# A change to a kernel

A Trainium2 kernel in raw Bass. Each change is traced through the code before it is run; then its result is given, and at the end why.

## The inputs

The reference program's inputs, by name, type and shape:

~~~text
x: float32 [32, 128, 128]
cond_512: float32 [32, 64]
itok_BxS_0_999: int32 [32, 128]
itok_BxS_0_4: int32 [32, 128]
cond_64: float32 [32, 64]
fside_Bx32_0: float32 [32, 32]
mask_BxS_ik0: int32 [32, 128]
L0_cond_k_aff_w: float32 [128, 64]
L0_cond_k_aff_b: float32 [128]
L0_cond_k_w: float32 [128, 128]
L0_cond_k_b: float32 [128]
L0_cond_o_aff_w: float32 [128, 64]
L0_cond_o_aff_b: float32 [128]
L0_cond_o_w: float32 [128, 128]
L0_cond_o_b: float32 [128]
L0_ffn_sim_matrix: float32 [128, 16]
L0_ffn_gates: float32 [16]
L0_ffn_q_proj: float32 [16, 128, 128]
L0_ffn_k_proj: float32 [16, 128, 128]
L0_ffn_v_proj: float32 [16, 128, 128]
L0_ffn_o_proj: float32 [16, 128, 128]
L1_cond_pw_g: float32 [125, 128]
L1_cond_pw_b: float32 [125, 128]
L1_cond_cp_g: float32 [5, 128]
L1_cond_cp_b: float32 [5, 128]
L1_cond_tm_g: float32 [5, 128]
L1_cond_tm_b: float32 [5, 128]
L1_cond_ms_g: float32 [3, 128]
L1_cond_ms_b: float32 [3, 128]
L1_cond_mem_W1: float32 [64, 128]
L1_cond_mem_b1: float32 [128]
L1_cond_mem_W2: float32 [128, 128]
L1_cond_mem_b2: float32 [128]
L1_cond_mem_g: float32 [128]
L1_cond_mem_be: float32 [128]
L1_cond_noi_W1: float32 [64, 128]
L1_cond_noi_b1: float32 [128]
L1_cond_noi_W2: float32 [128, 128]
L1_cond_noi_b2: float32 [128]
L1_cond_noi_g: float32 [128]
L1_cond_noi_be: float32 [128]
L1_cond_res_W1: float32 [32, 128]
L1_cond_res_b1: float32 [128]
L1_cond_res_W2: float32 [128, 128]
L1_cond_res_b2: float32 [128]
L1_cond_res_g: float32 [128]
L1_cond_res_be: float32 [128]
L1_cond_int_W1: float32 [768, 128]
L1_cond_int_b1: float32 [128]
L1_cond_int_W2: float32 [128, 128]
L1_cond_int_b2: float32 [128]
L1_cond_int_g: float32 [128]
L1_cond_int_be: float32 [128]
L1_cond_aw: float32 [6]
L1_ffn_router_w: float32 [8, 128]
L1_ffn_w_gate: float32 [8, 256, 128]
L1_ffn_w_up: float32 [8, 256, 128]
L1_ffn_w_down: float32 [8, 128, 256]
~~~

## The kernel

This version passes the check below. Parts that the changes do not touch are left out, as marked.

~~~python
from contextlib import ExitStack
import concourse.bass as bass
from concourse import mybir
F32 = mybir.dt.float32
F32R = mybir.dt.float32r
I32 = mybir.dt.int32
U32 = mybir.dt.uint32
ALU = mybir.AluOpType
ACT = mybir.ActivationFunctionType
AX = mybir.AxisListType.X
P = 128
NBATCH = 32
NTOK = NBATCH * P
TILES = 4
BLK = TILES * P
NBLK = NTOK // BLK
HEADS = 16
HD = P // HEADS
E0 = 16
E1 = 8
HID = 256
GROUP = NBLK // 2
EXPERT_ROWS = GROUP * BLK
MTILES = 2 * GROUP * BLK // P + E1 - 1
SORTED_ROWS = E1 * EXPERT_ROWS + (E1 - 1) * P
# ... lines 26 to 32 stand in the diff
NZ0 = NBLK * E0
class Signal:
    def __init__(self, sem, *names):
        self.sem, self.names, self.n = sem, names, 0
        self.place = {name: k for k, name in enumerate(names)}
    def at(self, b, name):
        return self.sem, b * len(self.names) + self.place[name] + 1
    def up(self, b, name):
        self.n += 1
        assert self.at(b, name)[1] == self.n, (name, b, self.n)
        return self.sem, 1
class Once:
    def __init__(self, engine):
        self.engine, self.reached = engine, {}
    def wait_ge(self, sem, value):
        if value > self.reached.get(id(sem), 0):
            self.engine.wait_ge(sem, value)
            self.reached[id(sem)] = value
def view(ap, offset, dims):
    return bass.AP(ap.tensor, ap.offset + offset, [list(ap.ap[0])] + dims)
def bc(ap, n):
    return ap.unsqueeze(2).broadcast_to([P, TILES, n])
def across(ap, n):
    return ap.unsqueeze(1).broadcast_to([P, TILES, n])
def col(j):
    return slice(j * P, (j + 1) * P)
def tiles_of(ap):
    return ap.rearrange("p (t f) -> p t f", t=TILES)
def numbered(*stems):
    out = []
    for s in stems:
        out += [s] if isinstance(s, str) else [f"{s[0]}{k}" for k in range(s[1])]
    return out
# ... lines 66 to 73 stand in the diff
    0, 1, 2, 3, 3, 4, 6, 7, 8, 9, 9, 11, 12, 13, 14)
COND_AT = (117, 124, 131, 138, 148, 158, 168, 178)
MLP, PARTS = 109, 130
TILES_AT = (154, 194)
ADD_A, ADD_B = 14, MTILES + 4
FIRST, END = XS, TILES_AT[1] + MTILES + 8
def build_program(nc, ins, out):
    with ExitStack() as ctx:
        build(nc, ins, out, ctx)
def build(nc, ins, out, ctx):
    def semaphore(name):
        return ctx.enter_context(nc.semaphore(name))
    def signal(name, *steps):
        return Signal(semaphore(name), *steps)
    def whole(name, shape, dt=F32):
        return ctx.enter_context(nc.sbuf_tensor(name, shape, dt))[:]
    region = {name: nc.bump_sbuf(4 * words)[0] for name, words in
              (("heads", 11712), ("projections", 14976), ("outputs", 9296))}
    at_word, end_word = {}, {"heads": 11712, "projections": 14976, "outputs": 9296}
    def placed(where, layer, name, shape, dt=F32):
        words = 1
        for n in shape[1:]:
# ... lines 96 to 101 left out
    def at(where, layer, name, shape, dt=F32):
        return placed(where, layer, name, shape, dt)[0]
# ... lines 104 to 119 left out
    zh = [whole(f"zh{k}", [P, BLK], F32R) for k in range(RING)]
    zl = [whole(f"zl{k}", [P, BLK], F32R) for k in range(RING)]
    wT = [whole(f"wT{k}", [LO + E0, BLK], F32R) for k in range(2)]
    style = whole("style", [P, 2, NBATCH])
    norms = whole("norms", [P, 80])
    H, J, O = "heads", "projections", "outputs"
    wqkv = [at(J, 0, f"wqkv{h}", [P, E0, 3, P], F32R) for h in ("hi", "lo")]
    x0T = several(3, J, 0, "x0T", [P, BLK])
    lg = at(J, 0, "lg", [P, TILES, E0 + 1])
    rt = at(J, 0, "rt", [P, TILES, 8, E0])
    rs = at(J, 0, "rs", [P, 8, TILES])
# ... lines 131 to 229 left out
    before = at(H, 1, "before", [P, TILES, E1])
# ... lines 231 to 260 left out
    pw_loaded = [semaphore(f"pw_loaded{k}") for k in range(NBLK)]
    rows_zeroed = [semaphore(f"rows_zeroed{k}") for k in range(2)]
    rows_written = [semaphore(f"rows_written{k}") for k in range(NBLK)]
# ... lines 264 to 269 left out
                                              "sig", "awmax", "awless", "awinv", "aw", "sel"))
    setup_act = signal("setup_act", "tanh", "awexp")
    zeroed = signal("zeroed", "whl0", "whl1", "row")
    weight_hi = signal("weight_hi", "w")
    weight_lo = signal("weight_lo", "w")
    keys_act = signal("keys_act", *numbered(("x", 4), ("k", 4), "kk0", "kk1", "kd0", "kd1", "dbl0", "dbl1", "mirror", "exp"))
    keys_pe = signal("keys_pe", "keys", "turned")
    keys_dve = signal("keys_dve", *numbered("p0", "s0", "p1", "s1", "p2", "s2", "p3", "s3", "top", "less", "total",
                                            "inverse"))
    av_made = signal("av_made", "av")
    av_made_dve = signal("av_made_dve", "av")
    vals_dve = signal("vals_dve", *numbered(("r", 16), "scaled"))
    outs_pe = signal("outs_pe", "turned", "outs")
    outs_act = signal("outs_act", *numbered(("s", 4), ("x", 4)))
    route_act = signal("route_act", "square", "exp", "hi", "wT")
    route_pe = signal("route_pe", "logits", "turned")
    route_dve = signal("route_dve", *numbered(
        "lg", "floor", "seed", "a0", "b0", "y0", "a1", "b1", "y1", "a2", "b2", "y2", "unit", "log",
        ("top", 4), ("idx", 4), "none", "gate", "pick", "first", "second", "less", "both", "put", "mask", "weigh",
        "sum", "inv", "w", "lo"))
    spread_made = signal("spread_made", "z")
    z_made = signal("z_made", "z")
# ... lines 292 to 297 stand in the diff
    out_pe = signal("out_pe", *numbered(("g", 16)))
    out_dve = signal("out_dve", *OUT_STEPS)
    cond_pe = signal("cond_pe", "first", "second", "turned", "base", "bias")
    cond_dve = signal("cond_dve", *numbered(("w", 6), "wx0", "wx", ("o", 3), ("bn", 3), ("ag", 3), "eps", "seed",
                                            ("n", 9), ("z", 3), "base", ("t", 6), "bias", ("hi", 4),
                                            ("tmp", 4), ("lo", 4), "marks", "filled"))
    cond_act = signal("cond_act", *numbered(("h", 3), ("T", 3)))
    tab_zeroed = signal("tab_zeroed", "tabT")
    ff_hi, ff_lo_dve, ff_lo = signal("ff_hi", "w"), signal("ff_lo_dve", "w"), signal("ff_lo", "w")
    norm_dve = signal("norm_dve", *["n1" + n for n in NORM], *["n2" + n for n in NORM])
    pn_pool = signal("pn_pool", "scaled", "shifted")
    feat_pe = signal("feat_pe", "t1", "t2", "tab2", "tab1", "t0", "tab0", "mixed", "h2")
    feat_act = signal("feat_act", *numbered("f1", "f2", "f0", ("s", 4)))
    feat_dve = signal("feat_dve", "onehot", "g2", "g1", "g0", "h2")
    norm3_dve = signal("norm3_dve", *NORM)
    y_pe = signal("y_pe", "turned", "router", "rank")
    y_act = signal("y_act", "y", "tanh")
    rows_pool = signal("rows_pool", "dest", "scaled", "second", "first")
    pick_dve = signal("pick_dve", *numbered("rl", ("top", 4), ("idx", 4), "diff", "pick", "chosen", "marks", "w0", "w1",
                                            "before", "places", "place", "filled", "pos"))
    map_dve = signal("map_dve", "counts", "tiles", "reset", "sum", "first", "reached", "expert", "starts", "start",
                     "tile", "row0", "row", "e")
# ... lines 320 to 329 left out
    def block_at(g, offset, width=1):
        b, k = divmod(g - offset, 16)
        return (b, k) if 0 <= b < NBLK and k < width else (-1, 0)
    def due(g, offset, stage_of):
        b, _ = block_at(g, offset)
        if b >= 0:
            stage_of(b)
# ... lines 337 to 344 left out
    def z_used(n):
        return projected.at(n, "z")
# ... lines 347 to 362 left out
    w_parts = [(0, 3 * P * e, 3 * P) for e in range(E0)] + [(1, 4 * P * k, 4 * P) for k in range(4)]
    w_flat = [[h.rearrange("p e i h -> p (e i h)") for h in wqkv], [h.rearrange("p e h -> p (e h)") for h in wo]]
    w_src = [ins["w_qkv"], ins["w_o"]]
    def part1(n):
        return w_raw[:, n, 1, :], wff[:, n, 0, :], wff[:, n, 1, :]
    block = ctx.enter_context(nc.Block())
    @block.tensor
    def _(e):
        w = Once(e)
        def turn(dst, src):
            return e.transpose(dst, src, ident)
        def setup():
            w.wait_ge(loaded["p64"], 16)
            for i in range(2):
                ins_ = e.matmul(bank[6][:, 32 * i:32 * i + 32], p64[:, 128 * i:128 * i + 128], p64[:, 256:288],
                                start=True, stop=True)
            ins_.then_inc(*setup_pe.up(0, "style"))
            w.wait_ge(*setup_dve.at(0, "squares"))
            for i in range(2):
                e.matmul(bank[6][:, 64 + 32 * i:96 + 32 * i], sq_w[:, i, :], sq_style[:, i, :], start=True, stop=True)
            w.wait_ge(loaded["const"], 16)
# ... lines 384 to 390 stand in the diff
            w.wait_ge(*keys_act.at(b, "x3"))
            e.matmul(bank[7], kwT, xsT, start=True, stop=True).then_inc(*keys_pe.up(b, "keys"))
        def keys_turned(b):
            w.wait_ge(*keys_act.at(b, "k3"))
            for j in range(TILES):
# ... lines 396 to 403 stand in the diff
            for j in range(TILES):
                i = turn(bank[7][:, col(j)], osum[:, j, :])
            i.then_inc(*outs_pe.up(b, "turned"))
        def outs(b):
            w.wait_ge(*outs_act.at(b, "s3"))
            e.matmul(bank[7], owT, osT, start=True, stop=True).then_inc(*outs_pe.up(b, "outs"))
        def logits(b):
            x0 = x0T[b % 3]
            w.wait_ge(*outs_act.at(b, "x3"))
            w.wait_ge(*route_act.at(b, "square"))
            w.wait_ge(*setup_dve.at(0, "sn"))
            for j in range(TILES):
                e.matmul(bank[7][:, 32 * j:32 * j + E0], x0[:, col(j)], sn, start=True, stop=True)
                i = e.matmul(bank[7][:, 32 * j + E0:32 * j + E0 + 1], x0sq[:, col(j)], ones[:, 0:1], start=True,
                             stop=True)
# ... lines 419 to 424 stand in the diff
        def spread(n):
            b, k = divmod(n, E0)
            w.wait_ge(*setup_dve.at(0, "sel"))
            w.wait_ge(*route_act.at(b, "wT"))
            if n >= 1:
                w.wait_ge(*z_made.at(n - 1, "z"))
            e.matmul(bank[3], sel[:, k, :], wT[b % 2], start=True, stop=True).then_inc(
                *spread_made.up(n, "z"))
        def project_hi(n):
# ... lines 434 to 443 stand in the diff
            k = n % E0
# ... lines 445 to 450 stand in the diff
            if b > 0:
                w.wait_ge(*attn_dve.at(b - 1, "lo"))
            for j in range(TILES):
                i = e.matmul(bank[6][:, col(j)], qT[0][:, col(j)], qT[1][:, col(j)], start=True, stop=True)
            i.then_inc(*attn_pe.up(b, "scores"))
        def p_turned(b):
            w.wait_ge(*attn_act.at(b, "p3"))
            for j in range(TILES):
                i = turn(bank[6][:, col(j)], pexp[:, j, :])
            i.then_inc(*attn_pe.up(b, "p_turned"))
        def v_turned(b):
            w.wait_ge(*attn_act.at(b, "pT"))
            for j in range(TILES):
                i = turn(bank[6][:, col(j)], qT[2][:, col(j)])
            i.then_inc(*attn_pe.up(b, "v_turned"))
        def values(b):
            w.wait_ge(*attn_act.at(b, "vT"))
            for j in range(TILES):
                i = e.matmul(bank[6][:, col(j)], v_tok[:, j, :], pT[:, col(j)], start=True, stop=True)
            i.then_inc(*attn_pe.up(b, "values"))
        def project_out(b, k):
            j, four = k // 4, k % 4
            es = slice(4 * four, 4 * four + 4)
            ob = bank[4 + k % 2]
            w.wait_ge(*weight_lo.at(len(w_parts) - 1, "w"))
            w.wait_ge(*attn_dve.at(b, "lo"))
            if b > 0 or k > 1:
                n = 16 * b + k - 2
                w.wait_ge(*out_dve.at(n // 16, f"e{4 * (n % 16) + 3}"))
            hi, lo = oh[b % 2][:, col(j)], ol[b % 2][:, col(j)]
            e.matmul(ob, hi, wo[0][:, es, :], start=True, stop=False)
            e.matmul(ob, hi, wo[1][:, es, :], start=False, stop=False)
            e.matmul(ob, lo, wo[0][:, es, :], start=False, stop=True).then_inc(*out_pe.up(b, f"g{k}"))
        def cond_first():
            w.wait_ge(*route_act.at(NBLK - 1, "wT"))
            w.wait_ge(loaded["pm64"], 16)
            w.wait_ge(loaded["pm32"], 16)
            for i, (wt, s) in enumerate(cond_in):
                ins_ = e.matmul(bank[7][:, 32 * i:32 * i + 32], wt, s, start=True, stop=True)
            ins_.then_inc(*cond_pe.up(0, "first"))
        def cond_second():
            w.wait_ge(*cond_act.at(0, "h2"))
            for i in range(3):
                ins_ = e.matmul(bank[7][0:NBATCH, 128 * i:128 * i + 128], mlp_h[:, i, :], mlp_W2[i], start=True,
                                stop=True)
            ins_.then_inc(*cond_pe.up(0, "second"))
        def cond_turned():
            w.wait_ge(*cond_dve.at(0, "z2"))
            for i in range(3):
                ins_ = e.transpose(bank[7][:, 32 * i:32 * i + 32], mlp_o[:, i, :], ident[0:NBATCH, 0:NBATCH])
            ins_.then_inc(*cond_pe.up(0, "turned"))
        def cond_base():
            w.wait_ge(*cond_act.at(0, "T2"))
            for i in range(3):
                ins_ = e.matmul(bank[7][:, 0:NBATCH], W1[:, 2 + i, :], mlp_T[:, i, :], start=i == 0, stop=i == 2)
            ins_.then_inc(*cond_pe.up(0, "base"))
        def cond_bias():
            w.wait_ge(*cond_dve.at(0, "t5"))
            for k, i in enumerate((0, 1, 5)):
                ins_ = e.matmul(bank[7][0:LO + 8, 128:256], tabT[:, k, :], W1[:, i, :], start=k == 0, stop=k == 2)
            ins_.then_inc(*cond_pe.up(0, "bias"))
# ... lines 512 to 595 left out
            e.matmul(both, xl[t % 2], hi, start=False, stop=True).then_inc(*gated.up(t, "t"))
        def hidden_turned(t):
            w.wait_ge(*hidden.at(t, "t"))
            if t > 0:
                w.wait_ge(*h_lo.at(t - 1, "t"))
            for i in range(2):
                ins_ = turn(bank[6][:, col(i)], hp[t % 2][:, col(i)])
            ins_.then_inc(*h_turned.up(t, "t"))
        def tile_down(t):
            hi, lo = (wff[:, expert_of[t], i, 2 * HID:3 * HID] for i in range(2))
            w.wait_ge(*h_hi.at(t, "t"))
            if t > 0:
                w.wait_ge(*weighed.at(t - 1, "t"))
            to = bank[4][:, 0:P]
            for i in range(2):
                c = col(i)
                e.matmul(to, hh[t % 2][:, c], hi[:, :, c], start=i == 0, stop=False)
                e.matmul(to, hh[t % 2][:, c], lo[:, :, c], start=False, stop=False)
            w.wait_ge(*h_lo.at(t, "t"))
            for i in range(2):
                c = col(i)
                ins_ = e.matmul(to, hl[t % 2][:, c], hi[:, :, c], start=False, stop=i == 1)
# ... lines 618 to 623 stand in the diff
            due(g, TURNED, keys_turned)
            due(g, O_TURNED, values_turned)
            due(g, OUTS, outs)
            due(g, LOGITS, logits)
            due(g, WT, weights_turned)
            due(g, SCORES, scores)
# ... lines 630 to 638 stand in the diff
                spread(g + 3)
            if g == MLP:
                cond_first()
            if g == MLP + 1:
                cond_second()
            if g == MLP + 3:
                cond_turned()
            if g == MLP + 4:
                cond_base()
            if g == MLP + 5:
                cond_bias()
            t = tile_at(g, 0)
            if t >= 0:
                tile_turned(t)
            t = tile_at(g, 1)
            if t >= 0:
                tile_gate(t)
            t = tile_at(g, 2)
            if t >= 0:
                hidden_turned(t)
            t = tile_at(g, 3)
            if t >= 0:
# ... lines 661 to 673 left out
    def _(e):
# ... lines 675 to 688 left out
        def setup():
# ... lines 690 to 694 left out
            for i, b in enumerate((k_aff_b, o_aff_b)):
                ins_ = e.tensor_scalar(style[:, i, :], bank[6][:, 32 * i:32 * i + 32], b, None, ALU.add)
            ins_.then_inc(*setup_dve.up(0, "style"))
# ... lines 698 to 705 left out
            e.tensor_tensor(sn, sim, norms[:, 64:80], ALU.mult).then_inc(*setup_dve.up(0, "sn"))
            w.wait_ge(*setup_act.at(0, "tanh"))
            e.tensor_scalar(sig_gates[:, 0, :], sig_gates[:, 1, :], 0.5, 0.5, ALU.mult, ALU.add).then_inc(
                *setup_dve.up(0, "sig"))
            e.tensor_reduce(aw_tmp[:, 0, 0:1], aw_rows, AX, ALU.max).then_inc(*setup_dve.up(0, "awmax"))
            w.wait_ge(*setup_dve.at(0, "awmax"))
            e.tensor_scalar(aw_tmp[:, 1, :], aw_rows, aw_tmp[:, 0, 0:1], None, ALU.subtract).then_inc(
                *setup_dve.up(0, "awless"))
            w.wait_ge(*setup_act.at(0, "awexp"))
            e.reciprocal(aw_tmp[:, 3, 1:2], aw_tmp[:, 3, 0:1]).then_inc(*setup_dve.up(0, "awinv"))
            w.wait_ge(*setup_dve.at(0, "awinv"))
            e.tensor_scalar(aw, aw_tmp[:, 2, :], aw_tmp[:, 3, 1:2], None, ALU.mult).then_inc(*setup_dve.up(0, "aw"))
            w.wait_ge(loaded["sel"], 16)
            e.tensor_copy(sel, sel_raw.unsqueeze(2).broadcast_to([LO + E0, E0, P])).then_inc(*setup_dve.up(0, "sel"))
        def product(b, j):
            k0 = kk[:, j, 0:P]
            if j == 0:
                w.wait_ge(*keys_act.at(b, "kk1"))
                if b > 0:
                    w.wait_ge(*keys_dve.at(b - 1, "s3"))
            else:
                w.wait_ge(*keys_dve.at(b, f"s{j - 1}"))
# ... lines 728 to 733 stand in the diff
            s = sc[b % 2]
            w.wait_ge(*keys_act.at(b, "mirror"))
            if b > 0:
                w.wait_ge(*keys_dve.at(b - 1, "less"))
            e.tensor_reduce(mx, s, AX, ALU.max).then_inc(*keys_dve.up(b, "top"))
            w.wait_ge(*keys_dve.at(b, "top"))
            e.tensor_tensor(s, s, view(mx, 0, [[HEADS, TILES], [1, HEADS], [0, HEADS]]), ALU.subtract).then_inc(
                *keys_dve.up(b, "less"))
        def total(b):
            w.wait_ge(*keys_act.at(b, "exp"))
            if b > 1:
                w.wait_ge(*vals_dve.at(b - 2, "scaled"))
            e.tensor_reduce(den[b % 2], sc[b % 2], AX, ALU.add).then_inc(
                *keys_dve.up(b, "total"))
            w.wait_ge(*keys_dve.at(b, "total"))
            e.reciprocal(den[b % 2], den[b % 2]).then_inc(*keys_dve.up(b, "inverse"))
        def av_product(b, n):
            dst, p, v = av_terms(b, n)
            k = av_count(b, n)[1]
            w.wait_ge(*keys_act.at(b, "exp"))
            if n >= 4:
                w.wait_ge(*vals_dve.at(b, f"r{n - 4}"))
            e.tensor_tensor(dst, p, v, ALU.mult).then_inc(*av_made_dve.up(k, "av"))
        def add_shifts(b, n):
            j, h0 = QH * n // HEADS, QH * n % HEADS
            await_av(w, b, n)
            if b > 0:
                w.wait_ge(*outs_pe.at(b - 1, "turned"))
            e.tensor_reduce(osum[:, j, HD * h0:HD * (h0 + QH)].rearrange("p (h d) -> p h d", d=HD),
                            av[n % 4].rearrange("p (h d s) -> p h d s", s=HEADS, d=HD), AX, ALU.add).then_inc(
                *vals_dve.up(b, f"r{n}"))
        def scale_values(b):
            on = osum.rearrange("p t (h d) -> p t h d", d=HD)
            w.wait_ge(*vals_dve.at(b, "r15"))
# ... lines 768 to 777 stand in the diff
            e.tensor_copy(lg, bank[7][:, 0:128].rearrange("p (t n) -> p t n", t=TILES)[:, :, 0:E0 + 1]).then_inc(
                *s.up(b, "lg"))
            w.wait_ge(*s.at(b, "lg"))
            e.tensor_scalar(r[0], lg[:, :, E0], 1e-24, None, ALU.max).then_inc(*s.up(b, "floor"))
            w.wait_ge(*s.at(b, "floor"))
            v, a, y = r[0], r[2], r[3]
            e.tensor_scalar(y.bitcast(I32), v.bitcast(I32), -0.5, float(RSQRT_SEED), ALU.mult, ALU.add).then_inc(
                *s.up(b, "seed"))
            w.wait_ge(*s.at(b, "seed"))
            for k in range(3):
                e.scalar_tensor_tensor(out=a, in0=y, scalar=-0.5, in1=y, op0=ALU.mult, op1=ALU.mult).then_inc(
                    *s.up(b, f"a{k}"))
                w.wait_ge(*s.at(b, f"a{k}"))
                e.tensor_tensor(a, a, v, ALU.mult).then_inc(*s.up(b, f"b{k}"))
                w.wait_ge(*s.at(b, f"b{k}"))
# ... lines 793 to 799 stand in the diff
            w.wait_ge(*s.at(b, "log"))
            for j in range(TILES):
                e.max(top[:, j, :], R[0][:, j, :]).then_inc(*s.up(b, f"top{j}"))
            w.wait_ge(*s.at(b, "top3"))
            for j in range(TILES):
# ... lines 805 to 811 stand in the diff
            e.tensor_tensor(R[2], across(iota, E0), bc(r[5], E0), ALU.is_equal).then_inc(*s.up(b, "second"))
            e.scalar_tensor_tensor(out=R[4], in0=R[0], scalar=0.0, in1=bc(r[7], E0), op0=ALU.max,
                                   op1=ALU.subtract).then_inc(*s.up(b, "less"))
            w.wait_ge(*s.at(b, "second"))
            e.tensor_tensor(R[1], R[1], R[2], ALU.add).then_inc(*s.up(b, "both"))
            w.wait_ge(*s.at(b, "both"))
            e.tensor_tensor(R[1], R[1], bc(r[6], E0), ALU.mult).then_inc(*s.up(b, "put"))
            w.wait_ge(*s.at(b, "put"))
            e.scalar_tensor_tensor(out=R[1], in0=R[0], scalar=0.0, in1=R[1], op0=ALU.is_gt, op1=ALU.add).then_inc(
                *s.up(b, "mask"))
        def weigh(b):
            s = route_dve
            r = [rs[:, i, :] for i in range(8)]
            R = [rt[:, :, i, :] for i in range(8)]
            w.wait_ge(*route_act.at(b, "exp"))
            w.wait_ge(*s.at(b, "mask"))
            e.tensor_tensor(R[5], R[5], R[1], ALU.mult).then_inc(*s.up(b, "weigh"))
            w.wait_ge(*s.at(b, "weigh"))
            e.tensor_reduce(r[1], R[5], AX, ALU.add).then_inc(*s.up(b, "sum"))
            w.wait_ge(*s.at(b, "sum"))
            e.reciprocal(r[2], r[1]).then_inc(*s.up(b, "inv"))
            w.wait_ge(*s.at(b, "inv"))
            if b > 2:
                w.wait_ge(*attn_dve.at(b - 3, "w_out"))
            e.tensor_tensor(w_tok[b % 3], R[5], bc(r[2], E0), ALU.mult).then_inc(*s.up(b, "w"))
        def weights_lo(b):
            w.wait_ge(*route_act.at(b, "hi"))
            wp = whl[b % 2]
            e.tensor_tensor(wp[:, :, LO:LO + E0], w_tok[b % 3], wp[:, :, 0:E0], ALU.subtract).then_inc(
                *route_dve.up(b, "lo"))
# ... lines 842 to 848 left out
        def attention_top(b):
# ... lines 850 to 855 left out
        def attention_weights(b):
            w.wait_ge(*attn_act.at(b, "p3"))
            e.reciprocal(sm[:, 3, :], sm[:, 2, :]).then_inc(*attn_dve.up(b, "inv"))
            w.wait_ge(*attn_dve.at(b, "inv"))
            w.wait_ge(*route_dve.at(b, "w"))
            if b > 1:
                w.wait_ge(*out_dve.at(b - 2, "whole3"))
            e.tensor_tensor(w_out[b % 2], w_tok[b % 3], bc(sm[:, 3, :], E0), ALU.mult).then_inc(
                *attn_dve.up(b, "w_out"))
        def values_lo(b):
            w.wait_ge(*attn_act.at(b, "hi"))
# ... lines 867 to 870 left out
        def add_out(b, k):
            j, four = k // 4, k % 4
            acc, odd = x1[:, TILES * b + j, :], x_odd[:, j % 2, :]
            ob = bank[4 + k % 2]
            w.wait_ge(loaded["x1"], 16)
            w.wait_ge(*attn_dve.at(b, "w_out"))
            w.wait_ge(*out_pe.at(b, f"g{k}"))
            for i in range(4):
                n = 4 * four + i
                weight = w_out[b % 2][:, j, n:n + 1]
                if n == 1:
                    if j > 1 or b > 0:
                        w.wait_ge(*out_dve.at(*((b, f"whole{j - 2}") if j > 1 else (b - 1, f"whole{j + 2}"))))
                    e.tensor_scalar(odd, ob[:, col(i)], weight, None, ALU.mult).then_inc(
                        *out_dve.up(b, f"e{4 * k + i}"))
                else:
                    if n > 1:
                        w.wait_ge(*out_dve.at(b, f"e{4 * k + i - 2}"))
                    part = odd if n % 2 else acc
                    e.scalar_tensor_tensor(out=part, in0=ob[:, col(i)], scalar=weight, in1=part, op0=ALU.mult,
                                           op1=ALU.add).then_inc(*out_dve.up(b, f"e{4 * k + i}"))
            if four == 3:
                w.wait_ge(*out_dve.at(b, f"e{4 * k + 3}"))
                e.tensor_tensor(acc, acc, odd, ALU.add).then_inc(*out_dve.up(b, f"whole{j}"))
        def cond_weights():
# ... lines 896 to 900 left out
            w.wait_ge(*outs_pe.at(NBLK - 1, "outs"))
# ... lines 902 to 982 left out
        def norm_x(b):
            w.wait_ge(*outs_pe.at(NBLK - 1, "outs"))
# ... lines 985 to 1049 left out
        def place(b):
# ... lines 1051 to 1054 left out
            elif b > 0:
# ... lines 1056 to 1115 left out
            e.tensor_tensor(dest[t % 4], xs[t % XS_RING][:, P:P + 1], pad_rows[:, t:t + 1], ALU.max).then_inc(
                *dest_made.up(t, "t"))
        def hide(t):
            w.wait_ge(*silued.at(t, "t"))
            if t > 1:
                w.wait_ge(*h_turned.at(t - 2, "t"))
            e.tensor_tensor(hp[t % 2], sg[t % 2], bank[1 + t % 2][:, HID:2 * HID], ALU.mult).then_inc(
                *hidden.up(t, "t"))
        def hidden_rest(t):
            w.wait_ge(*h_hi.at(t, "t"))
            if t > 1:
                w.wait_ge(*downed.at(t - 2, "t"))
            e.tensor_tensor(hl[t % 2], bank[6][:, 0:HID], hh[t % 2].bitcast(F32), ALU.subtract).then_inc(
                *h_lo.up(t, "t"))
        def add_result(b):
            rows = slice(TILES * b, TILES * (b + 1))
            w.wait_ge(parts_loaded[b % GROUP], 32 * (b // GROUP + 1))
            for i, step in enumerate(("first", "second")):
                e.tensor_tensor(x1[:, rows, :], x1[:, rows, :], parts[b % GROUP][:, i, :, :], ALU.add).then_inc(
                    *x_added.up(b, step))
                w.wait_ge(*x_added.at(b, step))
        setup()
# ... lines 1138 to 1146 stand in the diff
            if b >= 0:
                for n in (2 * k, 2 * k + 1):
                    if av_on_dve(b, n):
# ... lines 1150 to 1164 stand in the diff
                cond_norm()
            if g == MLP + 4:
                cond_base()
            if g == MLP + 5:
                cond_tables()
            t = tile_at(g, 0)
            if t >= 0:
                tile_rest(t)
                tile_dest(t)
            t = tile_at(g, 1)
            if t >= 0:
                hide(t)
            t = tile_at(g, 2)
            if t >= 0:
                hidden_rest(t)
            cond_due(g, H2, second_bias)
            cond_due(g, NORM3, norm_out)
            cond_due(g, ROUTER, choose)
            cond_due(g, RANK, place)
            cond_due(g, NORM1, norm_x)
            cond_due(g, F1, one_hot)
            cond_due(g, NORM2, norm_pn)
# ... lines 1187 to 1201 left out
    def _(e):
# ... lines 1203 to 1216 left out
        def inputs_scaled(b):
# ... lines 1218 to 1221 left out
            for j in range(TILES):
                c = TILES * b + j
                e.activation(xsT[:, col(j)], xT[b % 2][:, col(j)], ACT.Copy, bias=0.0,
                             scale=style[:, 0, c:c + 1]).then_inc(*keys_act.up(b, f"x{j}"))
        def keys_out(b):
            w.wait_ge(*keys_pe.at(b, "keys"))
            w.wait_ge(*setup_dve.at(0, "n8"))
            for j in range(TILES):
                c = TILES * b + j
                e.activation(kT[:, col(j)], bank[7][:, col(j)], ACT.Identity, scale=demod[0][:, c:c + 1],
                             bias=k_b).then_inc(*keys_act.up(b, f"k{j}"))
        def keys_copied(b):
# ... lines 1234 to 1236 left out
            for i, width in enumerate((P, P // 2)):
                e.activation(kk[:, :, i * P:i * P + width], banks4[7][:, :, 0:width], ACT.Copy).then_inc(
                    *keys_act.up(b, f"kk{i}"))
# ... lines 1240 to 1243 left out
            for i in range(2):
                e.activation(kd[b % 2][:, :, :, HEADS * i:HEADS * (i + 1)],
                             bank[7].rearrange("p (t h d) -> p t d h", t=TILES, d=HD), ACT.Copy).then_inc(
                    *keys_act.up(b, f"kd{i}"))
        def mirror(b):
            s = sc[b % 2]
            w.wait_ge(*keys_dve.at(b, "s3"))
            if b > 0:
                w.wait_ge(*keys_act.at(b - 1, "mirror"))
            for i in range(2):
                e.activation(dbl[:, :, HEADS * i:HEADS * (i + 1), :], s[:, :, :, 1:8], ACT.Copy).then_inc(
                    *keys_act.up(b, f"dbl{i}"))
            w.wait_ge(*keys_act.at(b, "dbl1"))
            e.activation(s[:, :, :, 9:16], view(dbl, 69, [[7 * 32, TILES], [7, HEADS], [6, 7]]),
                         ACT.Copy).then_inc(*keys_act.up(b, "mirror"))
        def exponents(b):
            w.wait_ge(*keys_dve.at(b, "less"))
            e.activation(sc[b % 2], sc[b % 2], ACT.Exp, bias=0.0, scale=HD ** -0.5).then_inc(*keys_act.up(b, "exp"))
        def outs_scaled(b):
# ... lines 1263 to 1269 left out
        def outs_out(b):
# ... lines 1271 to 1277 left out
        def square(b):
            w.wait_ge(*outs_act.at(b, "x3"))
            if b > 0:
                w.wait_ge(*route_pe.at(b - 1, "logits"))
            if b > 1:
                w.wait_ge(*attn_pe.at(b - 2, "values"))
            e.activation(x0sq, x0T[b % 3], ACT.Square).then_inc(*route_act.up(b, "square"))
        def route_exp(b):
            w.wait_ge(*route_dve.at(b, "less"))
            e.activation(rt[:, :, 5, :], rt[:, :, 4, :], ACT.Exp).then_inc(*route_act.up(b, "exp"))
        def weights_hi(b):
            w.wait_ge(*zeroed.at(0, "whl1"))
            w.wait_ge(*route_dve.at(b, "w"))
            if b > 1:
                w.wait_ge(*route_pe.at(b - 2, "turned"))
            e.activation(whl[b % 2][:, :, 0:E0].bitcast(F32R), w_tok[b % 3], ACT.Copy).then_inc(
                *route_act.up(b, "hi"))
        def weights_copied(b):
            w.wait_ge(*route_pe.at(b, "turned"))
            if b > 1:
                w.wait_ge(*spread_made.at(E0 * (b - 1) - 1, "z"))
            e.activation(wT[b % 2], bank[7][0:LO + E0, :], ACT.Copy).then_inc(*route_act.up(b, "wT"))
        def round_z(n):
            w.wait_ge(*z_made.at(n, "z"))
            if n >= RING:
# ... lines 1303 to 1314 stand in the diff
            if b > 0:
                w.wait_ge(*attn_pe.at(b - 1, "values"))
            for j in range(TILES):
                e.activation(pexp[:, j, :], bank[6][:, col(j)], ACT.Exp, scale=P ** -0.5, bias=sm[:, 1, j:j + 1],
                             accum_out=sm[:, 2, j:j + 1]).then_inc(*attn_act.up(b, f"p{j}"))
        def p_copied(b):
            w.wait_ge(*attn_pe.at(b, "p_turned"))
            w.wait_ge(*route_pe.at(min(b + 1, NBLK - 1), "logits"))
            if b > 0:
                w.wait_ge(*attn_pe.at(b - 1, "values"))
            e.activation(pT, bank[6], ACT.Copy).then_inc(*attn_act.up(b, "pT"))
        def v_copied(b):
            w.wait_ge(*attn_pe.at(b, "v_turned"))
            e.activation(v_tok.rearrange("p t h -> p (t h)"), bank[6], ACT.Copy).then_inc(*attn_act.up(b, "vT"))
        def values_hi(b):
            w.wait_ge(*attn_pe.at(b, "values"))
            if b > 1:
                w.wait_ge(*out_pe.at(b - 2, "g15"))
            e.activation(oh[b % 2], bank[6], ACT.Copy).then_inc(*attn_act.up(b, "hi"))
        def cond_hidden():
            w.wait_ge(*cond_pe.at(0, "first"))
            w.wait_ge(loaded["p1"], 16)
            w.wait_ge(*outs_pe.at(NBLK - 1, "outs"))
# ... lines 1338 to 1379 left out
            e.activation(r1[:, 1, :], r1[:, 0, :], ACT.Tanh, scale=0.5).then_inc(*y_act.up(b, "tanh"))
        def tile_rounded(t):
            w.wait_ge(*xs_turned.at(t, "t"))
            if t > 1:
                w.wait_ge(*gated.at(t - 2, "t"))
            e.activation(xh[t % 2], bank[0][:, 0:P], ACT.Copy).then_inc(*xs_hi.up(t, "t"))
        def silu(t):
            w.wait_ge(*gated.at(t, "t"))
            if t > 1:
                w.wait_ge(*hidden.at(t - 2, "t"))
            e.activation(sg[t % 2], bank[1 + t % 2][:, 0:HID], ACT.Silu).then_inc(*silued.up(t, "t"))
        def hidden_rounded(t):
            w.wait_ge(*h_turned.at(t, "t"))
            if t > 1:
                w.wait_ge(*downed.at(t - 2, "t"))
            e.activation(hh[t % 2], bank[6][:, 0:HID], ACT.Copy).then_inc(*h_hi.up(t, "t"))
        def result(t):
            w.wait_ge(*downed.at(t, "t"))
            if t >= 4:
                w.wait_ge(res_written[t % 4], 16 * (t // 4))
            e.activation(res[t % 4], bank[4][:, 0:P], ACT.Copy, bias=0.0,
                         scale=xs[t % XS_RING][:, P + 1:P + 2]).then_inc(*weighed.up(t, "t"))
# ... lines 1402 to 1427 stand in the diff
                cond_copied()
            if 0 <= g - PARTS < E1:
                weight1(g - PARTS)
            t = tile_at(g, 0)
            if t >= 0:
                tile_rounded(t)
            t = tile_at(g, 1)
            if t >= 0:
                silu(t)
            t = tile_at(g, 2)
            if t >= 0:
                hidden_rounded(t)
            t = tile_at(g, 3)
            if t >= 0:
                result(t)
            cond_due(g, YT, y_out)
            cond_due(g, ROUTER, choice_tanh)
            cond_due(g, F1, features_1)
            cond_due(g, F2, features_2)
            cond_due(g, F0, features_0)
            cond_due(g, MIX, mlp_in)
    @block.gpsimd
    def _(e):
# ... lines 1451 to 1457 left out
        def av_product(b, n):
            dst, p, v = av_terms(b, n)
            w.wait_ge(*keys_act.at(b, "exp"))
# ... lines 1461 to 1463 left out
        def split_z(n):
            w.wait_ge(*z_rounded.at(n, "z"))
            if n >= RING:
                w.wait_ge(*z_used(n - RING))
            e.tensor_tensor(zl[n % RING], z[n % 3], zh[n % RING].bitcast(F32), ALU.subtract).then_inc(
                *z_split.up(n, "z"))
        def tables_zeroed():
            w.wait_ge(*outs_pe.at(NBLK - 1, "outs"))
# ... lines 1472 to 1523 left out
        for g in range(FIRST, END):
# ... lines 1525 to 1528 left out
            b, k = block_at(g, VALS - 1, 8)
# ... lines 1530 to 1547 left out
    def _(e):
        w = Once(e)
        def load_x(b):
            if b > 1:
                w.wait_ge(*keys_act.at(b - 2, "x3"))
# ... lines 1553 to 1567 left out
        def load_experts(n):
            w.wait_ge(*projected.at(NZ0 - 1, "z"))
            e.dma_start(part1(n)[0], ins["w_ff"][:, n, :]).then_inc(ff_loaded[n], 16)
        def load_tile(t):
# ... lines 1572 to 1574 left out
            w.wait_ge(*out_dve.at(NBLK - 1, "whole3"))
# ... lines 1576 to 1610 left out
        for b in range(2, NBLK):
# ... lines 1612 to 1616 left out
        w.wait_ge(*outs_pe.at(NBLK - 1, "outs"))
# ... lines 1618 to 1636 left out
        for b in range(GROUP, NBLK):
            load_parts(b)
        for b in range(GROUP, NBLK):
            store(b)
        e.wait_ge(out_written, 16 * NBLK)
def layout(np, v):
# ... lines 1643 to 1678 left out
    token, tile = np.arange(NTOK).reshape(NBLK * TILES, P).T, np.arange(MTILES)
# ... lines 1680 to 1712 left out
~~~

## The check

Each version is built for the chip and then run in the instruction-level simulator with its race detector on. The run must end, and the outputs must be finite and agree with the reference within bounds. A version can fail by a data race, a semaphore race, a deadlock, NaN or inf, wrong values, a read of memory that it has not written, or a refusal by the build. The simulator fills memory that was never written with NaN and refuses most reads of bytes that still belong to an earlier tile.

## Change 1, to the kernel above

~~~diff
--- before.py
+++ after.py
@@ -26,7 +26,7 @@
 PAD_ROWS = 2 * MTILES * P
 ROW = P + 2
 XS_RING = 6
-RING = 5
+RING = 3
 QH = 4
 LO = 32
 RSQRT_SEED = 0x5F3759DF
@@ -66,8 +66,10 @@
 NORM = ["bn0", "bn1", "bn2", "bn3", "ag0", "ag1", "ag2", "ag3", "eps", "seed",
         "a0", "b0", "y0", "a1", "b1", "y1", "a2", "b2", "y2", "z0", "z1", "z2", "z3"]
 OUT_STEPS = [step for j in range(TILES) for step in [f"e{E0 * j + n}" for n in range(E0)] + [f"whole{j}"]]
-XS, KEYS, TURNED, PRODS, TOP, TOTAL, VALS, O_TURNED, OUTS, LOGITS, WEIGH, SPLIT, WT = (
-    -27, -26, -25, -22, -18, -17, -16, -8, -7, -6, -5, -4, -4)
+XS, KEYS, TURNED, TOP, TOTAL, VALS, O_TURNED, OUTS, LOGITS, UNIT, BEST, MASK, WEIGH, SPLIT, WT = (
+    -40, -39, -38, -26, -21, -20, -12, -11, -10, -9, -8, -7, -6, -5, -4)
+PROD = (-36, -34, -32, -28)
+SUM = (-35, -33, -30, -27)
 QT, SCORES, SOFT, PT, VT, PV, PROJ_OUT = 16, 17, 17, 18, 19, 20, 22
 WSPLIT = -24
 NORM1, PN, F1, NORM2, F2, TAB, F0, TAB0, MIX, H2, NORM3, YT, ROUTER, RANK, SORT = (
@@ -292,6 +294,7 @@
     z_rounded = signal("z_rounded", "z")
     z_split = signal("z_split", "z")
     projected = signal("projected", "z")
+    qk_ready = signal("qk_ready", "q", "k")
     attn_act = signal("attn_act", *numbered(("q", 3), ("p", 4), "pT", "vT", "hi"))
     attn_pe = signal("attn_pe", "scores", "p_turned", "v_turned", "values")
     attn_dve = signal("attn_dve", "max", "scale", "inv", "w_out", "lo")
@@ -384,7 +387,7 @@
             e.matmul(bank[6][:, 128:144], ones, sq_sim, start=True, stop=True).then_inc(*setup_pe.up(0, "norm"))
         def keys(b):
             if b > 1:
-                w.wait_ge(*route_act.at(b - 2, "wT"))
+                w.wait_ge(*route_dve.at(b - 2, "lg"))
             elif b == 1:
                 w.wait_ge(*keys_act.at(0, "kd1"))
             w.wait_ge(loaded["p0"], 16)
@@ -396,8 +399,8 @@
                 i = turn(bank[7][:, col(j)], kT[:, col(j)])
             i.then_inc(*keys_pe.up(b, "turned"))
         def values_turned(b):
-            if b + 1 < NBLK:
-                w.wait_ge(*keys_act.at(b + 1, "kd1"))
+            if b == 0:
+                w.wait_ge(*keys_act.at(1, "kd1"))
             else:
                 w.wait_ge(*route_act.at(b - 1, "wT"))
             w.wait_ge(*vals_dve.at(b, "scaled"))
@@ -419,6 +422,8 @@
             i.then_inc(*route_pe.up(b, "logits"))
         def weights_turned(b):
             w.wait_ge(*route_dve.at(b, "lo"))
+            if b + 2 < NBLK:
+                w.wait_ge(*keys_act.at(b + 2, "kd1"))
             for j in range(TILES):
                 i = turn(bank[7][0:LO + E0, col(j)], whl[b % 2][:, j, :])
             i.then_inc(*route_pe.up(b, "turned"))
@@ -434,10 +439,10 @@
             b, k = divmod(n, E0)
             if b == 0:
                 w.wait_ge(*weight_lo.at(k, "w"))
-            elif k == 0:
-                w.wait_ge(*attn_act.at(b - 1, "q2"))
             w.wait_ge(*z_rounded.at(n, "z"))
             for i in range(3):
+                if b > 0 and k == 0:
+                    w.wait_ge(*attn_act.at(b - 1, f"q{i}"))
                 e.matmul(bank[i], wqkv[0][:, k, i, :], zh[n % RING], start=k == 0, stop=False)
                 e.matmul(bank[i], wqkv[1][:, k, i, :], zh[n % RING], start=False, stop=False)
         def project_lo(n):
@@ -445,6 +450,8 @@
             w.wait_ge(*z_split.at(n, "z"))
             for i in range(3):
                 ins_ = e.matmul(bank[i], wqkv[0][:, k, i, :], zl[n % RING], start=False, stop=k == E0 - 1)
+                if k == E0 - 1 and i < 2:
+                    ins_.then_inc(*qk_ready.up(n // E0, ("q", "k")[i]))
             ins_.then_inc(*projected.up(n, "z"))
         def scores(b):
             w.wait_ge(*attn_act.at(b, "q2"))
@@ -618,6 +625,9 @@
             ins_.then_inc(*downed.up(t, "t"))
         setup()
         for g in range(FIRST, END):
+            out_block, out_step = block_at(g, PROJ_OUT, 16)
+            if g % 16 == 0 and out_block >= 0:
+                project_out(out_block, out_step)
             if 0 <= g < NZ0:
                 project_hi(g)
             due(g, KEYS, keys)
@@ -630,9 +640,8 @@
             due(g, PT, p_turned)
             due(g, VT, v_turned)
             due(g, PV, values)
-            b, k = block_at(g, PROJ_OUT, 16)
-            if b >= 0:
-                project_out(b, k)
+            if g % 16 and out_block >= 0:
+                project_out(out_block, out_step)
             if 0 <= g < NZ0:
                 project_lo(g)
             if 0 <= g + 3 < NZ0:
@@ -728,6 +737,7 @@
             e.tensor_tensor(prod, view(k0, 0, [[HD, HEADS], [0, 9], [1, HD]]),
                             view(k0, 0, [[HD, HEADS], [HD, 9], [1, HD]]), ALU.mult).then_inc(
                 *keys_dve.up(b, f"p{j}"))
+        def score_sum(b, j):
             w.wait_ge(*keys_dve.at(b, f"p{j}"))
             e.tensor_reduce(sc[b % 2][:, j, :, 0:9], prod, AX, ALU.add).then_inc(*keys_dve.up(b, f"s{j}"))
         def top_score(b):
@@ -768,10 +778,9 @@
             w.wait_ge(*keys_dve.at(b, "inverse"))
             e.tensor_tensor(on, on, den[b % 2].unsqueeze(3).broadcast_to([P, TILES, HEADS, HD]), ALU.mult).then_inc(
                 *vals_dve.up(b, "scaled"))
-        def route(b):
+        def inverse_norms(b):
             s = route_dve
             r = [rs[:, i, :] for i in range(8)]
-            R = [rt[:, :, i, :] for i in range(8)]
             w.wait_ge(*route_pe.at(b, "logits"))
             if b > 0:
                 w.wait_ge(*s.at(b - 1, "lo"))
@@ -793,7 +802,12 @@
                 e.scalar_tensor_tensor(out=y, in0=a, scalar=1.5, in1=y, op0=ALU.add, op1=ALU.mult).then_inc(
                     *s.up(b, f"y{k}"))
                 w.wait_ge(*s.at(b, f"y{k}"))
-            e.tensor_tensor(R[0], lg[:, :, 0:E0], bc(y, E0), ALU.mult).then_inc(*s.up(b, "unit"))
+        def best_logits(b):
+            s = route_dve
+            r = [rs[:, i, :] for i in range(8)]
+            R = [rt[:, :, i, :] for i in range(8)]
+            w.wait_ge(*s.at(b, "y2"))
+            e.tensor_tensor(R[0], lg[:, :, 0:E0], bc(r[3], E0), ALU.mult).then_inc(*s.up(b, "unit"))
             w.wait_ge(*s.at(b, "unit"))
             w.wait_ge(*setup_dve.at(0, "sig"))
             e.tensor_tensor(R[0], R[0], across(sig_gates[:, 0, :], E0), ALU.subtract).then_inc(*s.up(b, "log"))
@@ -805,7 +819,12 @@
                 e.max_index(topi[:, j, :], top[:, j, :], R[0][:, j, :]).then_inc(*s.up(b, f"idx{j}"))
             e.tensor_scalar(r[6], top[:, :, 0], 0.0, None, ALU.is_le).then_inc(*s.up(b, "none"))
             e.tensor_scalar(r[7], top[:, :, 0], 0.0, None, ALU.max).then_inc(*s.up(b, "gate"))
+        def active(b):
+            s = route_dve
+            r = [rs[:, i, :] for i in range(8)]
+            R = [rt[:, :, i, :] for i in range(8)]
             w.wait_ge(*s.at(b, "idx3"))
+            w.wait_ge(*s.at(b, "gate"))
             e.tensor_copy(rs[:, 4:6, :], topi[:, :, 0:2].rearrange("p t k -> p k t")).then_inc(*s.up(b, "pick"))
             w.wait_ge(*s.at(b, "pick"))
             e.tensor_tensor(R[1], across(iota, E0), bc(r[4], E0), ALU.is_equal).then_inc(*s.up(b, "first"))
@@ -1138,9 +1157,13 @@
         for g in range(FIRST, END):
             if 0 <= g + 2 < NZ0:
                 scale_input(g + 2)
-            b, j = block_at(g, PRODS, 4)
+            due(g, SCORES, attention_top)
+            due(g, PT, attention_weights)
+            due(g, PV, values_lo)
+            b, k = block_at(g, PROJ_OUT, 16)
             if b >= 0:
-                product(b, j)
+                add_out(b, k)
+            due(g, SPLIT, weights_lo)
             due(g, TOP, top_score)
             due(g, TOTAL, total)
             b, k = block_at(g, VALS, 8)
@@ -1150,15 +1173,13 @@
                         av_product(b, n)
                     add_shifts(b, n)
             due(g, VALS + 7, scale_values)
-            due(g, LOGITS, route)
+            for j in range(TILES):
+                due(g, SUM[j], lambda b: score_sum(b, j))
+                due(g, PROD[j], lambda b: product(b, j))
+            due(g, UNIT, inverse_norms)
+            due(g, BEST, best_logits)
+            due(g, MASK, active)
             due(g, WEIGH, weigh)
-            due(g, SPLIT, weights_lo)
-            due(g, SCORES, attention_top)
-            due(g, PT, attention_weights)
-            due(g, PV, values_lo)
-            b, k = block_at(g, PROJ_OUT, 16)
-            if b >= 0:
-                add_out(b, k)
             if g == MLP:
                 cond_weights()
             if g == MLP + 2:
@@ -1303,12 +1324,12 @@
                 w.wait_ge(*z_used(n - RING))
             e.activation(zh[n % RING], z[n % 3], ACT.Copy).then_inc(*z_rounded.up(n, "z"))
         def attention_in(b):
-            w.wait_ge(*projected.at(E0 * b + E0 - 1, "z"))
             if b == 0:
                 w.wait_ge(*weight_lo.at(len(w_parts) - 1, "w"))
             else:
                 w.wait_ge(*attn_pe.at(b - 1, "v_turned"))
             for i in range(3):
+                w.wait_ge(*(qk_ready.at(b, ("q", "k")[i]) if i < 2 else projected.at(E0 * b + E0 - 1, "z")))
                 e.activation(qT[i], bank[i], ACT.Copy).then_inc(*attn_act.up(b, f"q{i}"))
         def soft(b):
             w.wait_ge(*attn_dve.at(b, "scale"))
@@ -1402,26 +1423,26 @@
         setup()
         setup_exp()
         for g in range(FIRST, END):
+            due(g, QT, attention_in)
             if 0 <= g + 2 < NZ0:
                 round_z(g + 2)
+            due(g, O_TURNED, outs_scaled)
+            due(g, OUTS, outs_out)
+            due(g, LOGITS, square)
+            due(g, MASK, route_exp)
+            due(g, WEIGH, weights_hi)
+            due(g, WT, weights_copied)
+            due(g, SOFT, soft)
+            due(g, PT, p_copied)
+            due(g, VT, v_copied)
+            due(g, PV, values_hi)
             due(g, XS, inputs_scaled)
             due(g, KEYS, keys_out)
             due(g, TURNED, keys_copied)
             if 0 <= g - WSPLIT < len(w_parts):
                 weight(g - WSPLIT)
-            due(g, PRODS + 3, mirror)
+            due(g, SUM[3], mirror)
             due(g, TOP, exponents)
-            due(g, O_TURNED, outs_scaled)
-            due(g, OUTS, outs_out)
-            due(g, LOGITS, square)
-            due(g, WEIGH, route_exp)
-            due(g, SPLIT, weights_hi)
-            due(g, WT, weights_copied)
-            due(g, QT, attention_in)
-            due(g, SOFT, soft)
-            due(g, PT, p_copied)
-            due(g, VT, v_copied)
-            due(g, PV, values_hi)
             if g == MLP:
                 cond_hidden()
             if g == MLP + 3:
~~~

### Trace

1. Hunks in diff order.
- `RING = 5` becomes 3: `zh`, `zl`, `z_used(n - RING)`.
- Stage offsets change: `XS` -40, `KEYS` -39, `TURNED` -38, `PROD` (-36, -34, -32, -28), `SUM` (-35, -33, -30, -27), `TOP` -26, `TOTAL` -21, `VALS` -20, `O_TURNED` -12, `OUTS` -11, `LOGITS` -10, `UNIT` -9, `BEST` -8, `MASK` -7, `WEIGH` -6, `SPLIT` -5, `WT` -4.
- New signal `qk_ready`.
- `keys` waits for `lg` of b-2; `values_turned` and `weights_turned` change their bank 7 waits.
- `project_hi` waits per bank 0..2; `project_lo` increments `qk_ready`.
- PE: `project_out` goes first when `g % 16 == 0`.
- DVE: `product` and `route` are split, and the loop is reordered.
- ACT: `attention_in` waits per bank, and the loop is reordered.

2. Signal order. `up` asserts the order of names. `keys_dve` for block b: p0 -36, s0 -35, p1 -34, s1 -33, p2 -32, s2 -30, p3 -28, s3 -27, top -26, total -21; p0 of the next block falls at -20. It matches `"p0", "s0", ...` and never interleaves blocks. `route_dve`: lg..y2 at -9, unit..gate at -8, pick..mask at -7, weigh..w at -6, lo at -5; the next lg is at +7. `route_act`: square -10, exp -7, hi -6, wT -4. `keys_act`: x -40, k -39, kk and kd -38, mirror -27, exp -26, next x -24. All agree. The lambda over `j` is called inside the same pass, so its late binding is harmless.

3. Bank 7. PE order around block b: logits(b) at 16b-10, keys(b+2) at 16b-7, keys_turned(b+2) at 16b-6, weights_turned(b) at 16b-4, values_turned(b+1) at 16b+4. Does keys(b+2) overwrite logits still unread? `w.wait_ge(*route_dve.at(b - 2, "lg"))` waits for the only printed reader, the copy into `lg`. Does weights_turned(b) overwrite keys still unread? `keys_act.at(b + 2, "kd1")` is the last ACT copy of that bank. For b = 6 and 7 no such keys exist; `lo` of b follows `lg` of b on the DVE chain, so logits have been read. values_turned(0) at -12 follows keys(1) at -23, and waits `kd1` of 1. values_turned(b > 0) waits `wT` of b-1, the copy of the preceding user. keys(1) waits `kd1` of 0; keys(2) at -7 waits `lg` of 0, produced at -9. `cond_first` at 109 waits `wT` of 7, produced at 108. Every handover has its wait; the Trainium skill's PSUM page calls for guarding by bank, which this does.

4. Banks 0-2. At n = 16b+15, `project_lo` ends bank 0 and increments `q`, ends bank 1 and increments `k`, ends bank 2 and increments `projected`. `attention_in` takes these in order; while ACT reads bank 0, PE writes banks 1 and 2, which do not collide. The increments are attached to the matmuls, so by the Trainium skill's PSUM page they fire on completion. Next block: `project_hi(16b+16)` waits `q{i}` before the first write of each bank. qT reuse keeps `attn_pe.at(b - 1, "v_turned")`, which follows scores on PE. qT[0] may therefore be written before `projected`, but no reader of it remains. `qk_ready` counts 1, 2, then 3, 4, from one engine in order, so no other increment can meet its waits.

5. RING 3. ACT at g rounds n = g+2 into slot (g+2)%3 after `projected.at(g - 1)`. First trips: n = 0, 1, 2 take free slots; n = 3 at g = 1 waits projected 0 from PE g = 0. Last: n = 127 at g = 125 waits projected 124. Pool split_z(n) reads zh[n%3]; `project_lo(n)` waits `z_split` of n, so `projected` covers Pool's read too. A cycle? project_hi(g) needs z_rounded(g), which needs only projected(g-3). None. The `z` buffers have three slots as before; the waits of `scale_input` are left out.

6. Split `product`. `prod` is single: product(b,j) waits s{j-1}, or s3 of b-1 for j = 0; score_sum(b,j) waits p{j}. Does score_sum(b) at 16b-35 overwrite sc[b%2] while Pool still reads block b-2? Those reads feed `add_shifts(b-2)`, at 16b-52..-45 earlier on DVE, each after `await_av`; so Pool's reads have been observed. Block b-1 values at 16b-36..-29 use the other slot. ACT's reads and writes of that slot precede `exp` of b-2. den[b%2] keeps its wait on `scaled` of b-2. product(b,0) at -36 waits `kk1` from -38. The wait for overwriting `kk` is left out; its last reader p3(b-1) is at 16b-44, before 16b-38.

7. Split `route`. `best_logits` uses r[3], which is the `y` of `inverse_norms`, after waiting `y2`. `active` waits idx3 and the added `gate`, covering topi, r[6] and r[7]. R and r are rebuilt in each function. Overwriting by the next block is held by `lo` of b-1; ACT's read of R[4] lies before `exp`, which `weigh` awaits. Nothing is read early.

8. Other reused buffers under the shifted offsets. w_tok[b%3]: weigh at 16b-6, w_out(b-3) at 16b-30, with its wait. x0T ring of 3: written at 16b-11; block b-3 is last scaled at 16b-35. kd ring of 2: written at 16b-38, block b-2 values end at 16b-45; that wait is left out, but its source is earlier. x0sq and pT wait on each other: p_copied(b) at 16b+18 waits logits(b+1) at 16b+6; square(b+2) at 16b+22 waits values(b) at 16b+20. The earlier `LOGITS` therefore stays on the safe side by two steps. wT(b) at 16b-4 waits spread 16b-17, issued at 16b-20.

9. Does reordering make a cycle? By g mod 16:
- 0: project_out step 10 waits for out step 8, done by DVE two trips earlier; ACT `attention_in` waits only PE at g-1; project_hi then waits ACT's copies.
- 1: scores, attention_top, soft run PE to DVE to ACT.
- 4: values_turned waits scaled from 3; values_hi and values_lo follow.
- 5: outs after s3 from 4; mirror waits s3 from DVE's same trip, whose add_out needs PE 5, which needs no ACT work of trip 5.
- 6: logits waits square, now before exponents on ACT; exponents waits DVE, which waits PE's project_out after logits. square is ahead of exponents, so it closes.
- 9: ACT route_exp waits active; DVE first needs project_out of PE 9, whose keys needs x3 from 8. keys_out comes after route_exp, and only PE 10 needs it.
- 10: ACT weights_hi waits weigh; DVE's add_out needs PE 10 past keys_turned, which needs k3 from trip 9. Closed.
- 12: weights_turned waits lo from 11 and kd1 from 10; spread(16b) at 13 waits wT from 12.
No same-trip wait points back.

10. Overlays. Users of `outs_pe.at(NBLK - 1, "outs")` take over the heads region after g = 101, after every printed key and value step of block 7. The layout of heads is left out, so aliasing inside one layer cannot be read. `cond_hidden` at 109 and the banks after `wT` of 7 are unaffected. The smaller rings only free space; one semaphore is added.

11. Forecast. The riskiest new access is keys(b+2) writing bank 7 ahead of weights_turned(b); it closes by the `lg` wait before it and the `kd1` wait after it. The remaining risk is in left-out waits whose assumed stage distances might have changed. No fault was found; a pass is expected.

Verdict before the run: it passes the check (chance of passing: 87 in 100).

### Result

The version passed the check.

## Why change 1 passed

A near version deadlocked:

~~~text
DeadlockException: Deadlock detected!
simulate(): machine quiescent with 45 timeline(s) still parked — deadlock:
  core 0 I-13601: parked on SemWait { wait: SyncWait { sync_type: semaphore, id: 169, ant_name: Some("keys_dve"), wait_mode: sem_ge_imm, wait_value: Some(46), wait_reg: None }, receive_overhead_ns: 8 }
  core 0 I-15356: parked on SemWait { wait: SyncWait { sync_type: semaphore, id: 180, ant_name: Some("z_rounded"), wait_mode: sem_ge_imm, wait_value: Some(26), wait_reg: None }, receive_overhead_ns: 8 }
[cut]
~~~

From that version to this one:

~~~diff
--- before.py
+++ after.py
@@ -1427,11 +1427,4 @@
             if 0 <= g + 2 < NZ0:
                 round_z(g + 2)
-            due(g, XS, inputs_scaled)
-            due(g, KEYS, keys_out)
-            due(g, TURNED, keys_copied)
-            if 0 <= g - WSPLIT < len(w_parts):
-                weight(g - WSPLIT)
-            due(g, SUM[3], mirror)
-            due(g, TOP, exponents)
             due(g, O_TURNED, outs_scaled)
             due(g, OUTS, outs_out)
@@ -1444,4 +1437,11 @@
             due(g, VT, v_copied)
             due(g, PV, values_hi)
+            due(g, XS, inputs_scaled)
+            due(g, KEYS, keys_out)
+            due(g, TURNED, keys_copied)
+            if 0 <= g - WSPLIT < len(w_parts):
+                weight(g - WSPLIT)
+            due(g, SUM[3], mirror)
+            due(g, TOP, exponents)
             if g == MLP:
                 cond_hidden()
~~~

The tightest place is ACT's order in trips with g mod 16 = 6. `exponents` and `square` fall there together: TOP is -26 and LOGITS is -10.

Take g = 22. On DVE, `add_out(0, 0)` now stands before `top_score(3)`, so `less` of block 3 needs `out_pe` g0. On PE, `project_out(0, 0)` follows `logits(2)`, because 22 % 16 is not 0. `logits(2)` waits `route_act.at(b, "square")`. This version runs `due(g, LOGITS, square)` ahead of `due(g, TOP, exponents)`, so ACT releases PE before it waits for DVE.

The near version had `exponents` first. `keys_dve` has 12 steps per block, so 46 = 3 × 12 + 10, which is `less` of block 3, the wait in `exponents(3)`. The circle is exponents(3), top_score(3), add_out(0, 0), project_out(0, 0), logits(2), square(2), exponents(3). The message names neither engines nor this circle; I-13601 is likely that ACT wait. `z_rounded` 26 is n = 25, rounded at g = 23, the trip ACT never reaches; I-15356 is likely a consumer held up behind it.

The rule comes from the code: an engine's stream does not pass a wait, so an increment needed to satisfy that wait must not stand behind it.

On a chip. No chip run of this version is shown, and a pass in the simulator leaves that open.

The trace in hindsight. The forecast was right. Step 9 decided it: at residue 6 it names the circle and the placement of `square` that breaks it.

Four details are false. Step 1 lists `WT` among the changed offsets; it was -4 before too. Step 7 says R and r are rebuilt in each function; `inverse_norms` builds only `r`. Step 5 says z_rounded(g) "needs only projected(g-3)"; `round_z` also waits `z_made.at(n, "z")`. Step 9 says `attention_in` "waits only PE at g-1"; block 0 also waits `weight_lo`, and later blocks `v_turned` of b-1, from PE 13 trips earlier. None of them opens a circle in the run.

Steps 6, 8 and 10 rested partly on left-out waits for `kk`, `kd` and the layout of heads. The pass settles those doubts for the simulator.

To carry over. When stages are retimed and reordered over in-order engine streams, take each pair of stages that now share a trip on one engine, and follow the first one's wait through the other engines to see whether it needs the second.
